# A change to a kernel

A Trainium2 kernel in raw Bass for eight cores. Each change is traced through the code before it is run; then its result is given, and at the end why.

## The inputs

From the reference program:

~~~python
kernel_name = 'mk_sandwich_d1_jaxref_1024_971cbe'
def setup_inputs(seed: int = 0):
    np.random.seed(seed)
    _w = jnp.asarray
    def _L0_attn_setup():
        import jax, jax.numpy as jnp
        import numpy as np
        B, N, D_IN, D_OUT = (4, 2048, 1024, 1024)
        key = jax.random.key(seed)
        k = jax.random.split(key, 6)
        x = jax.random.normal(k[0], (B, N, D_IN), dtype=jnp.float32)
        sc_in = 1.0 / np.sqrt(D_IN)
        sc_out = 1.0 / np.sqrt(D_OUT)
        W_spin = jax.random.uniform(k[1], (D_OUT, D_IN), jnp.float32, -sc_in, sc_in)
        b_spin = jax.random.uniform(k[2], (D_OUT,), jnp.float32, -sc_in, sc_in)
        W_global = jax.random.uniform(k[3], (D_OUT, D_OUT), jnp.float32, -sc_out, sc_out)
        W_J = jax.random.uniform(k[4], (D_OUT, D_OUT), jnp.float32, -sc_out, sc_out)
        beta = jnp.ones((1,), dtype=jnp.float32)
        return {'x': x, 'W_spin': W_spin, 'b_spin': b_spin, 'W_global': W_global, 'W_J': W_J, 'beta': beta}
    _L0_attn_in = _L0_attn_setup()
    def _L0_ffn_setup():
        import jax, jax.numpy as jnp
        import numpy as np
        DIM = 1024
        HIDDEN = 3072
        SCALE = 1.0 / 127.0
        def _dequant(w_int, dtype):
            return w_int.astype(dtype) * jnp.asarray(SCALE, dtype)
        key = jax.random.key(seed)
        k_x, k_g, k_u, k_d = jax.random.split(key, 4)
        x = jax.random.normal(k_x, (4, 2048, DIM), dtype=jnp.float32)
        w_gate = jax.random.randint(k_g, (HIDDEN, DIM), -127, 128, dtype=jnp.int32)
        w_up = jax.random.randint(k_u, (HIDDEN, DIM), -127, 128, dtype=jnp.int32)
        w_down = jax.random.randint(k_d, (DIM, HIDDEN), -127, 128, dtype=jnp.int32)
        return {'x': x, 'w_gate': w_gate, 'w_up': w_up, 'w_down': w_down}
    _L0_ffn_in = _L0_ffn_setup()
    _d = {
        "L0_attn_x": _L0_attn_in["x"],
        "L0_attn_W_spin": _L0_attn_in["W_spin"],
        "L0_attn_b_spin": _L0_attn_in["b_spin"],
        "L0_attn_W_global": _L0_attn_in["W_global"],
        "L0_attn_W_J": _L0_attn_in["W_J"],
        "L0_attn_beta": _L0_attn_in["beta"],
        "L0_ffn_w_gate": _L0_ffn_in["w_gate"],
        "L0_ffn_w_up": _L0_ffn_in["w_up"],
        "L0_ffn_w_down": _L0_ffn_in["w_down"],
    }
    _x0 = _d["L0_attn_x"]
    _d["L0_attn_x"] = jax.random.normal(jax.random.fold_in(jax.random.key(seed), 1), (4, 4096, 1024), dtype=_x0.dtype)
    del _x0
    return _d
~~~

## The kernel

This version passes the check below.

~~~python
import numpy as np
from contextlib import ExitStack
import concourse.bass as bass
import concourse.mybir as mybir
from concourse.bass_utils import run_bass_kernel_spmd
F32 = mybir.dt.float32
BF16 = mybir.dt.bfloat16
I32 = mybir.dt.int32
AF = mybir.ActivationFunctionType
ALU = mybir.AluOpType
AX = mybir.AxisListType
P = 128
N = 4096
T = 2048
D = 1024
H = 3072
KC = D // P
HC = H // P
NT = N // P
NQ = T // P
NBLK = N // 512
EPS = 1e-5
INV32 = 1.0 / 32.0
INV127 = 1.0 / 127.0
RSQRT_MAGIC = float(0x5F3759DF)
KB = 1024
XSLOTS = 8
XAHEAD = 6
PHASE_A = ([("s", 0, 0), ("s", 1, 0), ("s", 0, 1), ("s", 1, 1)]
           + [(kind, b, h) for kind, b in
              [("e", 0), ("e", 1), ("s", 2), ("s", 3), ("s", 4), ("e", 2),
               ("s", 5), ("s", 6), ("s", 7), ("e", 3)] for h in range(2)])
DONE = {(kind, b): 4 * pos + 4 for pos, (kind, b, h) in enumerate(PHASE_A)
        if h == 1}
N_GRP = 4 * len(PHASE_A)
NPT = 8
SCALED_BY = "dpapdaad"
UNITS = ([(0, 0), (0, 1), (0, 2), (1, 0), (1, 1), (1, 2), (0, 3), (1, 3)]
         + [(hb, tb) for hb in range(2, HC) for tb in range(4)])
N_UNIT = len(UNITS)
LAST_UNIT = {hb: max(n for n, u in enumerate(UNITS) if u[0] == hb)
             for hb in range(HC)}
def build_program():
    nc = bass.Bass("TRN2", target_bir_lowering=False)
    x_d = nc.dram_tensor("x", [N, D], F32, kind="ExternalInput").ap()
    wspT_d = nc.dram_tensor("wspT", [D, D], F32, kind="ExternalInput").ap()
    wjT_d = nc.dram_tensor("wjT", [D, D], F32, kind="ExternalInput").ap()
    wglT_d = nc.dram_tensor("wglT", [D, D], F32, kind="ExternalInput").ap()
    bcol_d = nc.dram_tensor("b_col", [P, KC], F32, kind="ExternalInput").ap()
    beta_d = nc.dram_tensor("beta_col", [P, 1], F32, kind="ExternalInput").ap()
    wg_d = nc.dram_tensor("wg", [HC, P, KC, P], I32, kind="ExternalInput").ap()
    wu_d = nc.dram_tensor("wu", [HC, P, KC, P], I32, kind="ExternalInput").ap()
    wdT_d = nc.dram_tensor("wdT", [H, D], I32, kind="ExternalInput").ap()
    out_d = nc.dram_tensor("out", [T, D], F32, kind="ExternalOutput").ap()
    x1_d = nc.dram_tensor("x1_sc", [T, D], F32, kind="ExternalOutput").ap()
    x_t = x_d.rearrange("(k p) d -> k p d", p=P)
    x1_t = x1_d.rearrange("(k p) d -> k p d", p=P)
    out_t = out_d.rearrange("(k p) d -> k p d", p=P)
    wsp_r = wspT_d.rearrange("(j p) d -> p j d", p=P)
    wj_r = wjT_d.rearrange("(j p) d -> p j d", p=P)
    wgl_r = wglT_d.rearrange("(j p) d -> p j d", p=P)
    wd_r = wdT_d.rearrange("(c p) d -> p c d", p=P)
    ctx = ExitStack()
    with ctx:
        def sem(name):
            return ctx.enter_context(nc.semaphore(name))
        def sems(name, n):
            return [sem(f"{name}{i}") for i in range(n)]
        d_x = sems("d_x", XSLOTS)
        d_wa = sems("d_wa", KC)
        d_wb = sems("d_wb", 4)
        d_wj = sems("d_wj", 4)
        d_wgl = sem("d_wgl")
        d_small = sem("d_small")
        d_xnT = sems("d_xnT", XSLOTS)
        d_stok = sems("d_stok", 4)
        d_pT = sems("d_pT", 4)
        d_xn2T = sem("d_xn2T")
        d_xr = sems("d_xr", 2)
        d_x1st = sems("d_x1st", 2)
        d_gu = sems("d_gu", 3)
        d_wd = sem("d_wd")
        d_x1ld = sems("d_x1ld", 4)
        d_out = sems("d_out", 4)
        v_seq = sem("v_seq")
        l_id = sem("l_id")
        v_var0 = sem("v_var0")
        v_rb0 = sem("v_rb0")
        v_xn = sem("v_xn")
        v_mf = sem("v_mf")
        v_g = sem("v_g")
        v_sev = sem("v_sev")
        v_nmax = sem("v_nmax")
        v_z = sem("v_z")
        v_x1 = sem("v_x1")
        v_xn2 = sem("v_xn2")
        v_h = sem("v_h")
        v_var4 = sem("v_var4")
        v_o = sem("v_o")
        a_warm = sem("a_warm")
        a_sd0 = sem("a_sd0")
        a_xn = sem("a_xn")
        l_xn = sem("l_xn")
        a_xnT = sem("a_xnT")
        a_ev = sem("a_ev")
        a_exp = sem("a_exp")
        a_tanh = sem("a_tanh")
        a_silu = sem("a_silu")
        a_sd4 = sem("a_sd4")
        a_out = sem("a_out")
        p_tr = sem("p_tr")
        p_grp = sem("p_grp")
        p_g = sem("p_g")
        p_qk = sem("p_qk")
        p_pv = sem("p_pv")
        p_gate = sem("p_gate")
        p_up = sem("p_up")
        p_dn = sem("p_dn")
        l_sg = sem("l_sg")
        base = (nc.sbuf_base + 31) // 32 * 32
        def at(name, shape, dt, off):
            return nc.alloc_sbuf_tensor_at(name, shape, dt, offset=base + off)
        eT = at("eT", [P, KC, T], BF16, 0)
        xn2T = at("xn2T", [P, KC, T], BF16, 0)
        s_FM = at("s_FM", [P, KC, N], BF16, 32 * KB)
        s_tok = at("s_tok", [P, NT, D], BF16, 96 * KB)
        xs = at("xs", [P, XSLOTS, D], F32, 96 * KB)
        xn = at("xn", [P, XSLOTS, D], BF16, 128 * KB)
        xnT = [at("xnT_0", [P, KC, 512], BF16, 144 * KB),
               at("xnT_1", [P, KC, 512], BF16, 152 * KB),
               at("xnT_2", [P, KC, 512], BF16, 192 * KB)]
        wjT = at("wjT_sb", [P, KC, D], BF16, 160 * KB)
        wspT = at("wspT_sb", [P, KC, D], BF16, 176 * KB)
        wglT = at("wglT_sb", [P, KC, D], BF16, 176 * KB)
        S_sb = at("S_sb", [P, 4, 1024], F32, 160 * KB)
        pT = at("pT", [P, NT, P], BF16, 176 * KB)
        sg = at("sg", [P, D], F32, 184 * KB)
        g_bc = at("g_bc", [P, D], F32, 188 * KB)
        xr = at("xr", [P, 2, D], F32, 192 * KB)
        a_bf = at("a_bf", [P, D], BF16, 200 * KB)
        mf_bc = at("mf_bc", [P, KC, P], BF16, 200 * KB)
        xn2 = at("xn2", [P, D], BF16, 202 * KB)
        ident = at("ident", [P, P], BF16, 202 * KB)
        wgu = at("wgu", [P, 3, 2, KC, P], BF16, 32 * KB)
        silu_b = at("silu_b", [P, 2, 512], F32, 44 * KB)
        h_act = at("h_act", [P, HC, T], BF16, 48 * KB)
        wdT = at("wdT_sb", [P, HC, D], BF16, 144 * KB)
        x1b = at("x1b", [P, 4, D], F32, 0)
        ob = at("ob", [P, 4, D], F32, 16 * KB)
        so = [204 * KB]
        def small(name, n):
            t = at(name, [P, n], F32, so[0])
            so[0] += (4 * n + 31) // 32 * 32
            return t
        b_col = small("b_col_sb", KC)
        beta_col = small("beta_sb", 1)
        eps_col = small("eps_col", 1)
        st6 = small("st6", 48)
        mv0 = small("mv0", 2 * NPT)
        mv = small("mv", 8)
        nw = small("nw", 12)
        sd0 = small("sd0", NPT)
        ri0 = small("ri0", NPT)
        nb0 = small("nb0", NPT)
        racc = small("racc", KC * NBLK)
        mf = small("mf", KC)
        mx = small("mx", 8)
        nmx = small("nmx", 2)
        rs = small("rs", 8)
        rtot = small("rtot", 2)
        rinv = small("rinv", 2)
        c1 = small("c1", NQ)
        mv4 = small("mv4", 4)
        sd4 = small("sd4", 2)
        r4 = small("r4", 2)
        nm4 = small("nm4", 2)
        c4 = small("c4", 2)
        assert base + so[0] <= nc.sbuf_usable_end
        ps = ctx.enter_context(nc.psum_tensor("ps", [P, 8, 512], F32))
        def bank(i):
            return ps[:, i, :]
        def bank2(i):
            return ps[:, i:i + 2, :].rearrange("p a f -> p (a f)")
        def tbank(i):
            return ps[:, i, :].bitcast(BF16)
        def p_view(q):
            return S_sb[:, q, :].bitcast(BF16)[:, 0:1024]
        def scaled(k):
            e = SCALED_BY[k]
            return ({"d": v_xn, "a": a_xn, "p": l_xn}[e],
                    SCALED_BY[:k + 1].count(e))
        ND0 = SCALED_BY.count("d")
        def pv_bank(t):
            return 6 if t < NQ - 1 else 2
        block = ctx.enter_context(nc.Block())
        def sync_prog(sp):
            def xn_transpose(k):
                b = k // 4
                sp.wait_ge(v_xn, ND0 + k - NPT + 1)
                if b >= 3:
                    sp.wait_ge(p_grp, DONE[("s", b - 3)])
                sp.dma_start_transpose(
                    out=xnT[b % 3][:, :, (k % 4) * P:(k % 4 + 1) * P],
                    in_=xn[:, k % XSLOTS, :]).then_inc(d_xnT[k % XSLOTS], 16)
            def x_load(k):
                old = k - XSLOTS
                if old >= NPT:
                    sp.wait_ge(v_xn, ND0 + old - NPT + 1)
                else:
                    sp.wait_ge(*scaled(old))
                sp.dma_start(out=xs[:, k % XSLOTS, :], in_=x_t[k]
                             ).then_inc(d_x[k % XSLOTS], 16)
            sp.wait_ge(d_wj[1], 16)
            for k in range(NPT, NPT + XAHEAD):
                x_load(k)
            for k in range(NPT, NT):
                xn_transpose(k)
                if k + XAHEAD < NT:
                    x_load(k + XAHEAD)
            for g in range(4):
                sp.wait_ge(a_ev, DONE[("s", 2 * g + 1)])
                if g == 0:
                    sp.wait_ge(v_xn, ND0 + NT - NPT)
                    sp.wait_ge(a_xn, SCALED_BY.count("a"))
                    sp.wait_ge(l_xn, SCALED_BY.count("p"))
                if g == 2:
                    sp.wait_ge(p_tr, NPT)
                    for i in range(XSLOTS):
                        sp.wait_ge(d_xnT[i], 16 * (NT // XSLOTS - 1))
                if g == 3:
                    sp.wait_ge(p_grp, DONE[("s", 7)])
                for j in range(KC):
                    sp.dma_start_transpose(
                        out=s_tok[:, 8 * g:8 * g + 8, j * P:(j + 1) * P],
                        in_=s_FM[:, j, g * 1024:(g + 1) * 1024]
                        ).then_inc(d_stok[g], 16)
            for t in range(NQ + 2):
                u = t - 2
                for q in range(4):
                    if t < NQ:
                        sp.wait_ge(a_exp, 4 * t + q + 1)
                        if t == 0:
                            sp.wait_ge(p_g, 1)
                        else:
                            sp.wait_ge(p_pv, 4 * (t - 1) + q + 1)
                        sp.dma_start_transpose(
                            out=pT[:, 8 * q:8 * q + 8, :], in_=p_view(q)
                            ).then_inc(d_pT[q], 16)
                    if q == 1 and u >= 0:
                        sp.wait_ge(v_xn2, u + 1)
                        sp.wait_ge(p_qk, 4 * (u + 1))
                        sp.dma_start_transpose(
                            out=xn2T[:, :, u * P:(u + 1) * P], in_=xn2[:]
                            ).then_inc(d_xn2T, 16)
            def x1_load(t):
                if t < 4:
                    sp.wait_ge(p_up, N_UNIT)
                    sp.wait_ge(d_x1st[t % 2], 16 * (NQ // 2))
                else:
                    sp.wait_ge(v_o, t - 3)
                sp.dma_start(out=x1b[:, t % 4, :], in_=x1_t[t]
                             ).then_inc(d_x1ld[t % 4], 16)
            for t in range(4):
                x1_load(t)
            for t in range(NQ):
                if t + 4 < NQ:
                    x1_load(t + 4)
                if t < NQ - 1:
                    sp.wait_ge(a_out, t + 1)
                    sp.dma_start(out=out_t[t], in_=ob[:, t % 4, :]
                                 ).then_inc(d_out[t % 4], 16)
            for nb in range(2):
                sp.wait_ge(a_out, NQ + nb)
                sp.dma_start(out=out_t[NQ - 1][:, nb * 512:(nb + 1) * 512],
                             in_=ob[:, 3, nb * 512:(nb + 1) * 512]
                             ).then_inc(d_out[3], 16)
            for i in range(4):
                sp.wait_ge(d_out[i], 16 * (NQ // 4) + (16 if i == 3 else 0))
            for i in range(2):
                sp.wait_ge(d_x1st[i], 16 * (NQ // 2))
        def pool_prog(gp):
            gp.dma_start(out=b_col[:], in_=bcol_d).then_inc(d_small, 16)
            gp.dma_start(out=beta_col[:], in_=beta_d).then_inc(d_small, 16)
            gp.memset(ident[:], 1.0).then_inc(l_id, 1)
            gp.wait_ge(l_id, 1)
            gp.affine_select(out=ident[:], in_=ident[:], pattern=[[-1, P]],
                             compare_op=ALU.is_equal, fill=0.0, base=0,
                             channel_multiplier=1).then_inc(l_id, 1)
            for k in range(NPT):
                if SCALED_BY[k] == "p":
                    gp.wait_ge(v_rb0, k + 1)
                    gp.tensor_scalar(out=xn[:, k, :], in0=xs[:, k, :],
                                     scalar1=mv0[:, 2 * k:2 * k + 1],
                                     scalar2=ri0[:, k:k + 1],
                                     op0=ALU.subtract, op1=ALU.mult
                                     ).then_inc(l_xn, 1)
            gp.wait_ge(d_x[6], 16)
            for j in range(KC):
                gp.dma_start(out=wspT[:, j, 0:512], in_=wsp_r[:, j, 0:512]
                             ).then_inc(d_wa[j], 16)
            for i in range(4):
                gp.dma_start(out=wspT[:, 2 * i:2 * i + 2, 512:1024],
                             in_=wsp_r[:, 2 * i:2 * i + 2, 512:1024]
                             ).then_inc(d_wb[i], 16)
            for i in range(4):
                gp.dma_start(out=wjT[:, 2 * i:2 * i + 2, :],
                             in_=wj_r[:, 2 * i:2 * i + 2, :]
                             ).then_inc(d_wj[i], 16)
            gp.wait_ge(p_grp, DONE[("s", 7)])
            for i in range(4):
                gp.dma_start(out=wglT[:, 2 * i:2 * i + 2, :],
                             in_=wgl_r[:, 2 * i:2 * i + 2, :]
                             ).then_inc(d_wgl, 16)
            for t in range(2):
                gp.dma_start(out=xr[:, t, :], in_=x_t[t]).then_inc(d_xr[t], 16)
            gp.wait_ge(v_g, 1)
            for t in range(1, NQ + 2):
                if t - 1 < NQ:
                    gp.wait_ge(d_stok[(t - 1) // 8], 128)
                    if t >= 2:
                        gp.wait_ge(a_tanh, t - 1)
                    gp.tensor_tensor(out=sg[:], in0=s_tok[:, t - 1, :],
                                     in1=g_bc[:], op=ALU.add
                                     ).then_inc(l_sg, 1)
                if t == NQ:
                    gp.wait_ge(p_qk, 4 * NQ)
                    gp.wait_ge(d_pT[3], 16 * NQ)
                    for hb in range(3):
                        gp.dma_start(out=wgu[:, hb, 0], in_=wg_d[hb]
                                     ).then_inc(d_gu[hb], 16)
                        gp.dma_start(out=wgu[:, hb, 1], in_=wu_d[hb]
                                     ).then_inc(d_gu[hb], 16)
                u = t - 2
                if u >= 0:
                    gp.wait_ge(v_x1, u + 1)
                    gp.dma_start(out=x1_t[u], in_=xr[:, u % 2, :]
                                 ).then_inc(d_x1st[u % 2], 16)
                    if t < NQ:
                        gp.wait_ge(d_x1st[t % 2], 16 * (t // 2))
                        gp.wait_ge(v_xn2, u + 1)
                        gp.dma_start(out=xr[:, t % 2, :], in_=x_t[t]
                                     ).then_inc(d_xr[t % 2], 16)
            gp.wait_ge(a_tanh, NQ)
            for hb in range(3, HC):
                gp.wait_ge(p_up, LAST_UNIT[hb - 3] + 1)
                gp.dma_start(out=wgu[:, hb % 3, 0], in_=wg_d[hb]
                             ).then_inc(d_gu[hb % 3], 16)
                gp.dma_start(out=wgu[:, hb % 3, 1], in_=wu_d[hb]
                             ).then_inc(d_gu[hb % 3], 16)
                if 6 <= hb < 18 and hb % 2 == 0:
                    i = (hb - 6) // 2
                    gp.dma_start(out=wdT[:, 4 * i:4 * i + 4, :],
                                 in_=wd_r[:, 4 * i:4 * i + 4, :]
                                 ).then_inc(d_wd, 16)
        def pe_prog(pe):
            def tile_transposes(k):
                pe.wait_ge(*scaled(k))
                for j in range(KC):
                    tr = pe.transpose(tbank(k)[:, j * P:(j + 1) * P],
                                      xn[:, k, j * P:(j + 1) * P], ident[:])
                tr.then_inc(p_tr, 1)
            pe.wait_ge(l_id, 2)
            for k in range(4):
                tile_transposes(k)
            for pos, (kind, b, h) in enumerate(PHASE_A):
                w = wspT if kind == "s" else wjT
                b0 = 4 * (pos % 2)
                def moving(i):
                    if kind == "s":
                        return xnT[b % 3][:, i, :]
                    return s_FM[:, i, b * 512:(b + 1) * 512]
                if kind == "s" and b < 2:
                    pe.wait_ge(a_xnT, 4 * b + 4)
                elif kind == "s":
                    for k in range(4 * b, 4 * b + 4):
                        pe.wait_ge(d_xnT[k % XSLOTS], 16 * (k // XSLOTS))
                else:
                    pe.wait_ge(a_ev, DONE[("s", b)])
                if (kind, b, h) in (("s", 0, 0), ("s", 0, 1), ("e", 0, 0)):
                    if pos >= 2:
                        pe.wait_ge(a_ev, 4 * (pos - 1))
                    for i in range(KC):
                        if kind == "s" and h == 0:
                            pe.wait_ge(d_wa[i], 16)
                        elif kind == "s":
                            pe.wait_ge(d_wb[i // 2], 16)
                        else:
                            pe.wait_ge(d_wj[i // 2], 16)
                        for c in range(4):
                            o = (4 * h + c) * P
                            mm = pe.matmul(bank(b0 + c), w[:, i, o:o + P],
                                           moving(i), start=(i == 0),
                                           stop=(i == KC - 1))
                            if i == KC - 1:
                                mm.then_inc(p_grp, 1)
                        if pos == 0 and i < 4:
                            tile_transposes(4 + i)
                    continue
                for c in range(4):
                    o = (4 * h + c) * P
                    if pos >= 2:
                        pe.wait_ge(a_ev, 4 * (pos - 2) + c + 1)
                    for i in range(KC):
                        mm = pe.matmul(bank(b0 + c), w[:, i, o:o + P],
                                       moving(i), start=(i == 0),
                                       stop=(i == KC - 1))
                    mm.then_inc(p_grp, 1)
            def scores(t):
                for q in range(4):
                    n = 4 * t + q
                    slot = n % 3
                    if n < 3:
                        pe.wait_ge(a_ev, N_GRP - 8 + 2 * slot + 2)
                    else:
                        pe.wait_ge(v_sev, n - 2)
                    for half in range(2):
                        m0 = q * 1024 + half * 512
                        for j in range(KC):
                            mm = pe.matmul(bank(2 * slot + half),
                                           eT[:, j, t * P:(t + 1) * P],
                                           s_FM[:, j, m0:m0 + 512],
                                           start=(j == 0), stop=(j == KC - 1))
                    mm.then_inc(p_qk, 1)
            def values(t):
                for q in range(4):
                    if t == 0:
                        pe.wait_ge(d_stok[q], 128)
                        if q == 0:
                            pe.wait_ge(v_g, 1)
                    elif q == 0 and t < NQ - 1:
                        pe.wait_ge(v_z, t)
                    elif q == 0:
                        pe.wait_ge(v_sev, 4 * NQ)
                    pe.wait_ge(d_pT[q], 16 * (t + 1))
                    for nb in range(2):
                        for m in range(8 * q, 8 * q + 8):
                            mm = pe.matmul(bank(pv_bank(t) + nb), pT[:, m, :],
                                           s_tok[:, m, nb * 512:(nb + 1) * 512],
                                           start=(m == 0), stop=(m == NT - 1))
                    mm.then_inc(p_pv, 1)
            scores(0)
            pe.wait_ge(d_wgl, 64)
            pe.wait_ge(v_mf, 1)
            pe.wait_ge(a_ev, N_GRP)
            for nb in range(2):
                for j in range(KC):
                    mm = pe.matmul(bank(6 + nb), mf_bc[:, j, :],
                                   wglT[:, j, nb * 512:(nb + 1) * 512],
                                   start=(j == 0), stop=(j == KC - 1))
            mm.then_inc(p_g, 1)
            for t in range(1, NQ):
                scores(t)
                values(t - 1)
            values(NQ - 1)
            for n, (hb, tb) in enumerate(UNITS):
                pe.wait_ge(d_gu[hb % 3], 32 * (hb // 3 + 1))
                pe.wait_ge(d_xn2T, 16 * (4 * tb + 4))
                if n < 2:
                    pe.wait_ge(v_sev, 4 * NQ)
                elif n < 4:
                    pe.wait_ge(v_z, NQ)
                else:
                    pe.wait_ge(a_silu, n - 3)
                for j in range(KC):
                    mm = pe.matmul(bank(n % 4), wgu[:, hb % 3, 0, j, :],
                                   xn2T[:, j, tb * 512:(tb + 1) * 512],
                                   start=(j == 0), stop=(j == KC - 1))
                mm.then_inc(p_gate, 1)
                if n >= 4:
                    pe.wait_ge(v_h, n - 3)
                for j in range(KC):
                    mm = pe.matmul(bank(4 + n % 4), wgu[:, hb % 3, 1, j, :],
                                   xn2T[:, j, tb * 512:(tb + 1) * 512],
                                   start=(j == 0), stop=(j == KC - 1))
                mm.then_inc(p_up, 1)
            pe.wait_ge(d_wd, 16 * 6)
            for t in range(NQ):
                slot = t % 4
                if t % 4 == 0:
                    pe.wait_ge(v_h, N_UNIT - 4 + t // 4 + 1)
                if t == 0:
                    pe.wait_ge(a_silu, N_UNIT - 2)
                elif t == 1:
                    pe.wait_ge(a_silu, N_UNIT)
                elif t == 2:
                    pe.wait_ge(v_h, N_UNIT - 2)
                elif t == 3:
                    pe.wait_ge(v_h, N_UNIT)
                else:
                    pe.wait_ge(v_o, t - 3)
                for nb in range(2):
                    for c in range(HC):
                        mm = pe.matmul(bank(2 * slot + nb),
                                       h_act[:, c, t * P:(t + 1) * P],
                                       wdT[:, c, nb * 512:(nb + 1) * 512],
                                       start=(c == 0), stop=(c == HC - 1))
                    mm.then_inc(p_dn, 1)
        def act_prog(s):
            for k in range(XSLOTS):
                s.dma_start(out=xs[:, k, :], in_=x_t[k]).then_inc(d_x[k], 16)
            s.wait_ge(v_seq, 1)
            s.activation(out=sd0[:, 0:1], in_=eps_col[:], func=AF.Sqrt
                         ).then_inc(a_warm, 1)
            s.wait_ge(a_warm, 1)
            def xnT_copy(k):
                s.wait_ge(p_tr, k + 1)
                s.copy(out=xnT[k // 4][:, :, (k % 4) * P:(k % 4 + 1) * P],
                       in_=tbank(k).rearrange("p (j f) -> p j f", f=P)
                       ).then_inc(a_xnT, 1)
            for k in range(NPT):
                s.wait_ge(v_var0, k + 1)
                s.activation(out=sd0[:, k:k + 1], in_=mv0[:, 2 * k + 1:2 * k + 2],
                             func=AF.Sqrt, bias=eps_col[:]).then_inc(a_sd0, 1)
                if SCALED_BY[k] == "a":
                    s.wait_ge(v_rb0, k + 1)
                    s.activation(out=xn[:, k, :], in_=xs[:, k, :],
                                 func=AF.Identity, bias=nb0[:, k:k + 1],
                                 scale=ri0[:, k:k + 1]).then_inc(a_xn, 1)
                if k >= 1:
                    xnT_copy(k - 1)
            xnT_copy(NPT - 1)
            s.wait_ge(d_small, 32)
            for pos, (kind, b, h) in enumerate(PHASE_A):
                for c4_ in range(4):
                    c = 4 * h + c4_
                    src = bank(4 * (pos % 2) + c4_)
                    s.wait_ge(p_grp, 4 * pos + c4_ + 1)
                    if kind == "s":
                        s.activation(out=s_FM[:, c, b * 512:(b + 1) * 512],
                                     in_=src, func=AF.Identity,
                                     bias=b_col[:, c:c + 1], scale=1.0,
                                     accum_out=racc[:, c * NBLK + b:
                                                    c * NBLK + b + 1]
                                     ).then_inc(a_ev, 1)
                    else:
                        s.copy(out=eT[:, c, b * 512:(b + 1) * 512],
                               in_=src).then_inc(a_ev, 1)
            for t in range(NQ + 2):
                u = t - 2
                if u >= 0:
                    s.wait_ge(v_z, u + 1)
                    if u >= 1:
                        s.wait_ge(v_x1, u)
                    s.activation(out=a_bf[:], in_=sg[:], func=AF.Tanh,
                                 scale=beta_col[:]).then_inc(a_tanh, 1)
                if t < NQ:
                    s.wait_ge(v_nmax, t + 1)
                    for q in range(4):
                        s.activation(out=p_view(q), in_=S_sb[:, q, :],
                                     func=AF.Exp,
                                     bias=nmx[:, t % 2:t % 2 + 1], scale=1.0,
                                     accum_out=rs[:, 4 * (t % 2) + q:
                                                  4 * (t % 2) + q + 1]
                                     ).then_inc(a_exp, 1)
            for n in range(N_UNIT):
                s.wait_ge(p_gate, n + 1)
                if n == 0:
                    s.wait_ge(p_qk, 4 * NQ)
                if n >= 2:
                    s.wait_ge(v_h, n - 1)
                s.activation(out=silu_b[:, n % 2, :], in_=bank(n % 4),
                             func=AF.Silu).then_inc(a_silu, 1)
            for t in range(NQ):
                par = t % 2
                s.wait_ge(v_var4, t + 1)
                if t >= 2:
                    s.wait_ge(v_o, t - 1)
                s.activation(out=sd4[:, par:par + 1],
                             in_=mv4[:, 2 * par + 1:2 * par + 2],
                             func=AF.Sqrt, bias=eps_col[:]).then_inc(a_sd4, 1)
                parts = [(0, 1024)] if t < NQ - 1 else [(0, 512), (512, 1024)]
                for i, (f0, f1) in enumerate(parts):
                    s.wait_ge(v_o, t + i + 1)
                    s.activation(out=ob[:, t % 4, f0:f1],
                                 in_=ob[:, t % 4, f0:f1], func=AF.Identity,
                                 bias=c4[:, par:par + 1], scale=1.0
                                 ).then_inc(a_out, 1)
        def vec_prog(v):
            seq = [0]
            def mark(i):
                i.then_inc(v_seq, 1)
                seq[0] += 1
            def settle():
                v.wait_ge(v_seq, seq[0])
            def rsqrt(y, var, m, sq):
                w, yi, wi = nw[:, 0:sq], y.bitcast(I32), None
                h = nw[:, 4:4 + sq]
                mark(v.tensor_scalar(out=w, in0=var, scalar1=EPS, scalar2=m,
                                     op0=ALU.add, op1=ALU.mult))
                settle()
                wi = w.bitcast(I32)
                mark(v.tensor_scalar(out=yi, in0=wi, scalar1=1, scalar2=None,
                                     op0=ALU.logical_shift_right))
                settle()
                mark(v.tensor_scalar(out=yi, in0=yi, scalar1=-1.0,
                                     scalar2=RSQRT_MAGIC, op0=ALU.mult,
                                     op1=ALU.add))
                settle()
                for _ in range(3):
                    mark(v.tensor_tensor(out=h, in0=y, in1=y, op=ALU.mult))
                    settle()
                    mark(v.scalar_tensor_tensor(out=h, in0=h, scalar=-0.5,
                                                in1=w, op0=ALU.mult,
                                                op1=ALU.mult))
                    settle()
                    mark(v.scalar_tensor_tensor(out=y, in0=h, scalar=1.5,
                                                in1=y, op0=ALU.add,
                                                op1=ALU.mult))
                    settle()
            mark(v.memset(eps_col[:], EPS))
            def stats0(k):
                o = 12 * (k % 4)
                v.wait_ge(d_x[k], 16)
                v.bn_stats(out=st6[:, o:o + 6], in_=xs[:, k, 0:512])
                mark(v.bn_stats(out=st6[:, o + 6:o + 12],
                                in_=xs[:, k, 512:1024]))
                settle()
                v.bn_aggr(out=mv0[:, 2 * k:2 * k + 2],
                          in_=st6[:, o:o + 12]).then_inc(v_var0, 1)
            def scale0(k):
                v.wait_ge(a_sd0, k + 1)
                mark(v.reciprocal(out=ri0[:, k:k + 1], in_=sd0[:, k:k + 1]))
                settle()
                v.scalar_tensor_tensor(out=nb0[:, k:k + 1],
                                       in0=mv0[:, 2 * k:2 * k + 1],
                                       scalar=-1.0, in1=ri0[:, k:k + 1],
                                       op0=ALU.mult, op1=ALU.mult
                                       ).then_inc(v_rb0, 1)
                if SCALED_BY[k] == "d":
                    v.tensor_scalar(out=xn[:, k, :], in0=xs[:, k, :],
                                    scalar1=mv0[:, 2 * k:2 * k + 1],
                                    scalar2=ri0[:, k:k + 1],
                                    op0=ALU.subtract, op1=ALU.mult
                                    ).then_inc(v_xn, 1)
            stats0(0)
            for k in range(1, NPT):
                stats0(k)
                scale0(k - 1)
            scale0(NPT - 1)
            v.wait_ge(v_var0, NPT)
            for b in range(NPT // 4, NBLK):
                for i in range(4):
                    k = 4 * b + i
                    slot = k % XSLOTS
                    v.wait_ge(d_x[slot], 16 * (k // XSLOTS + 1))
                    v.bn_stats(out=st6[:, 12 * i:12 * i + 6],
                               in_=xs[:, slot, 0:512])
                    mark(v.bn_stats(out=st6[:, 12 * i + 6:12 * i + 12],
                                    in_=xs[:, slot, 512:1024]))
                    settle()
                    mark(v.bn_aggr(out=mv[:, 2 * i:2 * i + 2],
                                   in_=st6[:, 12 * i:12 * i + 12]))
                settle()
                var = mv[:].rearrange("p (i c) -> p i c", c=2)[:, :, 1]
                rsqrt(nw[:, 8:12], var, 1.0, 4)
                for i in range(4):
                    k = 4 * b + i
                    slot = k % XSLOTS
                    if k < 2 * XSLOTS:
                        v.wait_ge(p_tr, slot + 1)
                    else:
                        v.wait_ge(d_xnT[slot], 16 * (k // XSLOTS - 1))
                    v.tensor_scalar(out=xn[:, slot, :], in0=xs[:, slot, :],
                                    scalar1=mv[:, 2 * i:2 * i + 1],
                                    scalar2=nw[:, 8 + i:9 + i],
                                    op0=ALU.subtract, op1=ALU.mult
                                    ).then_inc(v_xn, 1)
                v.wait_ge(v_xn, ND0 + 4 * b + 4 - NPT)
            v.wait_ge(a_ev, DONE[("s", 7)])
            mark(v.tensor_reduce(
                out=mf[:], in_=racc[:].rearrange("p (c b) -> p c b", b=NBLK),
                op=ALU.add, axis=AX.X))
            settle()
            v.tensor_scalar(out=mf_bc[:],
                            in0=mf[:].unsqueeze(2).to_broadcast([P, KC, P]),
                            scalar1=1.0 / N, scalar2=None, op0=ALU.mult
                            ).then_inc(v_mf, 1)
            def scores_out(t, q):
                n = 4 * t + q
                v.wait_ge(p_qk, n + 1)
                if t >= 1:
                    v.wait_ge(d_pT[q], 16 * t)
                v.tensor_scalar(out=S_sb[:, q, :], in0=bank2(2 * (n % 3)),
                                scalar1=INV32, scalar2=None, op0=ALU.mult,
                                op1=ALU.max,
                                accum_out=mx[:, 4 * (t % 2) + q:
                                             4 * (t % 2) + q + 1]
                                ).then_inc(v_sev, 1)
            def row_max(t):
                v.wait_ge(v_sev, 4 * t + 4)
                v.tensor_reduce(out=nmx[:, t % 2:t % 2 + 1],
                                in_=mx[:, 4 * (t % 2):4 * (t % 2) + 4],
                                op=ALU.max, axis=AX.X, negate=True
                                ).then_inc(v_nmax, 1)
            def row_sum(t):
                c = slice(t % 2, t % 2 + 1)
                v.wait_ge(a_exp, 4 * t + 4)
                mark(v.tensor_reduce(out=rtot[:, c],
                                     in_=rs[:, 4 * (t % 2):4 * (t % 2) + 4],
                                     op=ALU.add, axis=AX.X))
                settle()
                mark(v.reciprocal(out=rinv[:, c], in_=rtot[:, c]))
            def field(u):
                settle()
                v.wait_ge(p_pv, 4 * u + 4)
                v.wait_ge(l_sg, u + 1)
                v.scalar_tensor_tensor(out=sg[:], in0=bank2(pv_bank(u)),
                                       scalar=rinv[:, u % 2:u % 2 + 1],
                                       in1=sg[:], op0=ALU.mult, op1=ALU.add
                                       ).then_inc(v_z, 1)
            def stats(src, o):
                v.bn_stats(out=st6[:, o:o + 6], in_=src[:, 0:512])
                mark(v.bn_stats(out=st6[:, o + 6:o + 12],
                                in_=src[:, 512:1024]))
                settle()
                mark(v.bn_aggr(out=mv[:, o // 6:o // 6 + 2],
                               in_=st6[:, o:o + 12]))
                settle()
            def ln1_stats(u):
                v.wait_ge(a_tanh, u + 1)
                stats(a_bf, 0)
            def ln1_apply(u):
                rsqrt(nw[:, 8:9], mv[:, 1:2], 1.0, 1)
                v.wait_ge(d_xr[u % 2], 16 * (u // 2 + 1))
                v.scalar_tensor_tensor(out=xr[:, u % 2, :], in0=a_bf[:],
                                       scalar=nw[:, 8:9],
                                       in1=xr[:, u % 2, :],
                                       op0=ALU.mult, op1=ALU.add
                                       ).then_inc(v_x1, 1)
                mark(v.scalar_tensor_tensor(out=c1[:, u:u + 1],
                                            in0=mv[:, 0:1], scalar=-1.0,
                                            in1=nw[:, 8:9], op0=ALU.mult,
                                            op1=ALU.mult))
            def ln2_stats(u):
                v.wait_ge(v_x1, u + 1)
                stats(xr[:, u % 2, :], 12)
            def ln2_apply(u):
                rsqrt(nw[:, 9:10], mv[:, 3:4], 127.0 * 127.0, 1)
                if u >= 1:
                    v.wait_ge(d_xn2T, 16 * u)
                v.tensor_scalar(out=xn2[:], in0=xr[:, u % 2, :],
                                scalar1=mv[:, 2:3], scalar2=nw[:, 9:10],
                                op0=ALU.subtract, op1=ALU.mult
                                ).then_inc(v_xn2, 1)
            def h_mul(n):
                hb, tb = UNITS[n]
                v.wait_ge(a_silu, n + 1)
                v.wait_ge(p_up, n + 1)
                v.scalar_tensor_tensor(
                    out=h_act[:, hb, tb * 512:(tb + 1) * 512],
                    in0=silu_b[:, n % 2, :], scalar=INV127,
                    in1=bank(4 + n % 4), op0=ALU.mult, op1=ALU.mult
                    ).then_inc(v_h, 1)
            for t in range(NQ + 1):
                u = t - 2
                if u >= 0:
                    field(u)
                if t < NQ:
                    scores_out(t, 0)
                if u >= 0:
                    ln1_stats(u)
                if t < NQ:
                    scores_out(t, 1)
                if u >= 0:
                    ln1_apply(u)
                if t < NQ:
                    scores_out(t, 2)
                if u >= 0:
                    ln2_stats(u)
                if t < NQ:
                    scores_out(t, 3)
                    row_max(t)
                if t == 0:
                    v.wait_ge(p_g, 1)
                    v.tensor_copy(out=g_bc[:], in_=bank2(6)).then_inc(v_g, 1)
                if u >= 0:
                    ln2_apply(u)
                if t < NQ:
                    row_sum(t)
            u = NQ - 1
            field(u)
            ln1_stats(u)
            ln1_apply(u)
            h_mul(0)
            ln2_stats(u)
            h_mul(1)
            ln2_apply(u)
            for n in range(2, N_UNIT):
                h_mul(n)
            for t in range(NQ):
                par = t % 2
                slot = t % 4
                o = 24 * par
                v.wait_ge(p_dn, 2 * t + 1)
                v.bn_stats(out=st6[:, o:o + 6], in_=bank(2 * slot))
                v.wait_ge(p_dn, 2 * t + 2)
                mark(v.bn_stats(out=st6[:, o + 6:o + 12],
                                in_=bank(2 * slot + 1)))
                settle()
                v.bn_aggr(out=mv4[:, 2 * par:2 * par + 2],
                          in_=st6[:, o:o + 12]).then_inc(v_var4, 1)
                v.wait_ge(v_var4, t + 1)
                mark(v.tensor_scalar(out=nm4[:, par:par + 1],
                                     in0=mv4[:, 2 * par:2 * par + 1],
                                     scalar1=-1.0, scalar2=None,
                                     op0=ALU.mult))
                v.wait_ge(a_sd4, t + 1)
                mark(v.reciprocal(out=r4[:, par:par + 1],
                                  in_=sd4[:, par:par + 1]))
                settle()
                if t >= 2:
                    v.wait_ge(a_out, t - 1)
                mark(v.scalar_tensor_tensor(out=c4[:, par:par + 1],
                                            in0=r4[:, par:par + 1],
                                            scalar=nm4[:, par:par + 1],
                                            in1=c1[:, t:t + 1],
                                            op0=ALU.mult, op1=ALU.add))
                settle()
                v.wait_ge(d_x1ld[slot], 16 * (t // 4 + 1))
                if t >= 4:
                    v.wait_ge(d_out[slot], 16 * (t // 4))
                parts = [(0, 1024)] if t < NQ - 1 else [(0, 512), (512, 1024)]
                for f0, f1 in parts:
                    v.scalar_tensor_tensor(out=ob[:, slot, f0:f1],
                                           in0=bank2(2 * slot)[:, f0:f1],
                                           scalar=r4[:, par:par + 1],
                                           in1=x1b[:, slot, f0:f1],
                                           op0=ALU.mult, op1=ALU.add
                                           ).then_inc(v_o, 1)
        block.sync(sync_prog)
        block.gpsimd(pool_prog)
        block.tensor(pe_prog)
        block.scalar(act_prog)
        block.vector(vec_prog)
    return nc
_NC_CACHE = None
def _get_nc():
    global _NC_CACHE
    if _NC_CACHE is None:
        _NC_CACHE = build_program()
    return _NC_CACHE
def kernel(L0_attn_x, L0_attn_W_spin, L0_attn_b_spin, L0_attn_W_global,
           L0_attn_W_J, L0_attn_beta, L0_ffn_w_gate, L0_ffn_w_up,
           L0_ffn_w_down):
    x = np.asarray(L0_attn_x, np.float32)
    wsp = np.asarray(L0_attn_W_spin, np.float32)
    bsp = np.asarray(L0_attn_b_spin, np.float32)
    wgl = np.asarray(L0_attn_W_global, np.float32)
    wj = np.asarray(L0_attn_W_J, np.float32)
    beta = np.asarray(L0_attn_beta, np.float32).reshape(-1)[0]
    wg = np.asarray(L0_ffn_w_gate, np.int32)
    wu = np.asarray(L0_ffn_w_up, np.int32)
    wd = np.asarray(L0_ffn_w_down, np.int32)
    wspT = np.ascontiguousarray(wsp.T)
    wjT = np.ascontiguousarray(wj.T)
    wglT = np.ascontiguousarray(wgl.T)
    wg_l = np.ascontiguousarray(
        wg.reshape(HC, P, KC, P).transpose(0, 3, 2, 1))
    wu_l = np.ascontiguousarray(
        wu.reshape(HC, P, KC, P).transpose(0, 3, 2, 1))
    wdT = np.ascontiguousarray(wd.T)
    b_col = np.ascontiguousarray(bsp.reshape(KC, P).T)
    beta_col = np.full((P, 1), beta, np.float32)
    in_maps = []
    for c in range(8):
        b, h = c // 2, c % 2
        xp = np.ascontiguousarray(
            np.concatenate([x[b, h * T:(h + 1) * T],
                            x[b, (1 - h) * T:(2 - h) * T]], 0))
        in_maps.append({
            "x": xp, "wspT": wspT, "wjT": wjT, "wglT": wglT,
            "b_col": b_col, "beta_col": beta_col,
            "wg": wg_l, "wu": wu_l, "wdT": wdT,
        })
    nc = _get_nc()
    res = run_bass_kernel_spmd(nc, in_maps, core_ids=list(range(8)))
    out = np.empty((4, N, D), np.float32)
    for c in range(8):
        b, h = c // 2, c % 2
        out[b, h * T:(h + 1) * T] = res.results[c]["out"]
    return out
~~~

## The check

Each version is built for the chip and then run in the instruction-level simulator with its race detector on. The run must end, and the outputs must be finite and agree with the reference within bounds. A version can fail by a data race, a semaphore race, a deadlock, NaN or inf, wrong values, a read of memory that it has not written, or a refusal by the build. The simulator fills memory that was never written with NaN and refuses most reads of bytes that still belong to an earlier tile. The race detector takes semaphore waits and drains, with what follows from them, as order. Queue order serves between TensorE's matmuls and transposes, except in the row-tile case below; on another engine it does not order a compute instruction's write after an earlier compute instruction's read, whatever the distance. It also counts as data races, when nothing orders them, two engines on one PSUM bank and 32-partition quadrant, reads included; two matmuls from different row tiles of one tiling mode into one bank and quadrant; and two Pool instructions in which different Q7 cores both read or both write the same 16 partitions, the cores being counted from each operand's start partition. A wait on an engine's compute instruction covers its earlier compute instructions. Most reads of SBUF or PSUM bytes last written under another tensor's name are refused, padding included.

## Change 1, to the kernel above

~~~diff
--- before.py
+++ after.py
@@ -34,7 +34,7 @@
         if h == 1}
 N_GRP = 4 * len(PHASE_A)
 NPT = 8
-SCALED_BY = "dpapdaad"
+SCALED_BY = "dadaadad"
 UNITS = ([(0, 0), (0, 1), (0, 2), (1, 0), (1, 1), (1, 2), (0, 3), (1, 3)]
          + [(hb, tb) for hb in range(2, HC) for tb in range(4)])
 N_UNIT = len(UNITS)
@@ -96,11 +96,12 @@
         v_xn2 = sem("v_xn2")
         v_h = sem("v_h")
         v_var4 = sem("v_var4")
+        v_c4 = sem("v_c4")
         v_o = sem("v_o")
+        a_h2 = sem("a_h2")
         a_warm = sem("a_warm")
         a_sd0 = sem("a_sd0")
         a_xn = sem("a_xn")
-        l_xn = sem("l_xn")
         a_xnT = sem("a_xnT")
         a_ev = sem("a_ev")
         a_exp = sem("a_exp")
@@ -187,8 +188,7 @@
             return S_sb[:, q, :].bitcast(BF16)[:, 0:1024]
         def scaled(k):
             e = SCALED_BY[k]
-            return ({"d": v_xn, "a": a_xn, "p": l_xn}[e],
-                    SCALED_BY[:k + 1].count(e))
+            return ({"d": v_xn, "a": a_xn}[e], SCALED_BY[:k + 1].count(e))
         ND0 = SCALED_BY.count("d")
         def pv_bank(t):
             return 6 if t < NQ - 1 else 2
@@ -222,7 +222,6 @@
                 if g == 0:
                     sp.wait_ge(v_xn, ND0 + NT - NPT)
                     sp.wait_ge(a_xn, SCALED_BY.count("a"))
-                    sp.wait_ge(l_xn, SCALED_BY.count("p"))
                 if g == 2:
                     sp.wait_ge(p_tr, NPT)
                     for i in range(XSLOTS):
@@ -269,11 +268,9 @@
                     sp.wait_ge(a_out, t + 1)
                     sp.dma_start(out=out_t[t], in_=ob[:, t % 4, :]
                                  ).then_inc(d_out[t % 4], 16)
-            for nb in range(2):
-                sp.wait_ge(a_out, NQ + nb)
-                sp.dma_start(out=out_t[NQ - 1][:, nb * 512:(nb + 1) * 512],
-                             in_=ob[:, 3, nb * 512:(nb + 1) * 512]
-                             ).then_inc(d_out[3], 16)
+            sp.wait_ge(v_o, NQ + 1)
+            sp.dma_start(out=out_t[NQ - 1][:, 512:D], in_=ob[:, 3, 512:D]
+                         ).then_inc(d_out[3], 16)
             for i in range(4):
                 sp.wait_ge(d_out[i], 16 * (NQ // 4) + (16 if i == 3 else 0))
             for i in range(2):
@@ -286,15 +283,7 @@
             gp.affine_select(out=ident[:], in_=ident[:], pattern=[[-1, P]],
                              compare_op=ALU.is_equal, fill=0.0, base=0,
                              channel_multiplier=1).then_inc(l_id, 1)
-            for k in range(NPT):
-                if SCALED_BY[k] == "p":
-                    gp.wait_ge(v_rb0, k + 1)
-                    gp.tensor_scalar(out=xn[:, k, :], in0=xs[:, k, :],
-                                     scalar1=mv0[:, 2 * k:2 * k + 1],
-                                     scalar2=ri0[:, k:k + 1],
-                                     op0=ALU.subtract, op1=ALU.mult
-                                     ).then_inc(l_xn, 1)
-            gp.wait_ge(d_x[6], 16)
+            gp.wait_ge(d_x[4], 16)
             for j in range(KC):
                 gp.dma_start(out=wspT[:, j, 0:512], in_=wsp_r[:, j, 0:512]
                              ).then_inc(d_wa[j], 16)
@@ -507,10 +496,15 @@
                 s.copy(out=xnT[k // 4][:, :, (k % 4) * P:(k % 4 + 1) * P],
                        in_=tbank(k).rearrange("p (j f) -> p j f", f=P)
                        ).then_inc(a_xnT, 1)
+            def sqrt0(k):
+                s.wait_ge(v_var0, k + 1)
+                s.activation(out=sd0[:, k:k + 1],
+                             in_=mv0[:, 2 * k + 1:2 * k + 2],
+                             func=AF.Sqrt, bias=eps_col[:]).then_inc(a_sd0, 1)
+            sqrt0(0)
             for k in range(NPT):
-                s.wait_ge(v_var0, k + 1)
-                s.activation(out=sd0[:, k:k + 1], in_=mv0[:, 2 * k + 1:2 * k + 2],
-                             func=AF.Sqrt, bias=eps_col[:]).then_inc(a_sd0, 1)
+                if k + 1 < NPT:
+                    sqrt0(k + 1)
                 if SCALED_BY[k] == "a":
                     s.wait_ge(v_rb0, k + 1)
                     s.activation(out=xn[:, k, :], in_=xs[:, k, :],
@@ -568,13 +562,19 @@
                 s.activation(out=sd4[:, par:par + 1],
                              in_=mv4[:, 2 * par + 1:2 * par + 2],
                              func=AF.Sqrt, bias=eps_col[:]).then_inc(a_sd4, 1)
-                parts = [(0, 1024)] if t < NQ - 1 else [(0, 512), (512, 1024)]
-                for i, (f0, f1) in enumerate(parts):
-                    s.wait_ge(v_o, t + i + 1)
-                    s.activation(out=ob[:, t % 4, f0:f1],
-                                 in_=ob[:, t % 4, f0:f1], func=AF.Identity,
-                                 bias=c4[:, par:par + 1], scale=1.0
-                                 ).then_inc(a_out, 1)
+                f1 = D if t < NQ - 1 else 512
+                if t == NQ - 1:
+                    s.wait_ge(v_c4, NQ)
+                    s.activation(out=ob[:, 3, 512:D], in_=bank(7),
+                                 func=AF.Identity, bias=c4[:, par:par + 1],
+                                 scale=r4[:, par:par + 1]).then_inc(a_h2, 1)
+                s.wait_ge(v_o, t + 1)
+                s.activation(out=ob[:, t % 4, 0:f1], in_=ob[:, t % 4, 0:f1],
+                             func=AF.Identity, bias=c4[:, par:par + 1],
+                             scale=1.0).then_inc(a_out, 1)
+            s.wait_ge(a_out, NQ)
+            s.dma_start(out=out_t[NQ - 1][:, 0:512], in_=ob[:, 3, 0:512]
+                        ).then_inc(d_out[3], 16)
         def vec_prog(v):
             seq = [0]
             def mark(i):
@@ -810,23 +810,25 @@
                 settle()
                 if t >= 2:
                     v.wait_ge(a_out, t - 1)
-                mark(v.scalar_tensor_tensor(out=c4[:, par:par + 1],
-                                            in0=r4[:, par:par + 1],
-                                            scalar=nm4[:, par:par + 1],
-                                            in1=c1[:, t:t + 1],
-                                            op0=ALU.mult, op1=ALU.add))
-                settle()
+                v.scalar_tensor_tensor(out=c4[:, par:par + 1],
+                                       in0=r4[:, par:par + 1],
+                                       scalar=nm4[:, par:par + 1],
+                                       in1=c1[:, t:t + 1], op0=ALU.mult,
+                                       op1=ALU.add).then_inc(v_c4, 1)
                 v.wait_ge(d_x1ld[slot], 16 * (t // 4 + 1))
                 if t >= 4:
                     v.wait_ge(d_out[slot], 16 * (t // 4))
-                parts = [(0, 1024)] if t < NQ - 1 else [(0, 512), (512, 1024)]
-                for f0, f1 in parts:
-                    v.scalar_tensor_tensor(out=ob[:, slot, f0:f1],
-                                           in0=bank2(2 * slot)[:, f0:f1],
-                                           scalar=r4[:, par:par + 1],
-                                           in1=x1b[:, slot, f0:f1],
-                                           op0=ALU.mult, op1=ALU.add
-                                           ).then_inc(v_o, 1)
+                f1 = D if t < NQ - 1 else 512
+                v.scalar_tensor_tensor(out=ob[:, slot, 0:f1],
+                                       in0=bank2(2 * slot)[:, 0:f1],
+                                       scalar=r4[:, par:par + 1],
+                                       in1=x1b[:, slot, 0:f1],
+                                       op0=ALU.mult, op1=ALU.add
+                                       ).then_inc(v_o, 1)
+            v.wait_ge(a_h2, 1)
+            v.tensor_tensor(out=ob[:, 3, 512:D], in0=ob[:, 3, 512:D],
+                            in1=x1b[:, 3, 512:D], op=ALU.add
+                            ).then_inc(v_o, 1)
         block.sync(sync_prog)
         block.gpsimd(pool_prog)
         block.tensor(pe_prog)
~~~

### Trace

1. The hunks in order.
- `SCALED_BY` becomes "dadaadad": owners of `xn[:, k]`, and `ND0`.
- Semaphores `v_c4` and `a_h2` are added, `l_xn` removed; `scaled` loses "p".
- SP's g == 0 wait on `l_xn` goes.
- SP's tail: one DMA for `ob[:, 3, 512:D]` after `v_o` 17, where two DMAs followed `a_out`.
- Pool: its `tensor_scalar` loop goes, and the weight gate moves from `d_x[6]` to `d_x[4]`.
- ACT's start: `sqrt0(k + 1)` runs ahead of scaling k.
- ACT's tail: at t = 15, bank 7 goes to `ob[:, 3, 512:D]` after `v_c4` 16, the lower half follows, and ACT issues the lower DMA.
- DVE's tail: c4 increments `v_c4` with no settle; one `ob` write per t; a final `tensor_tensor` after `a_h2`.

2. Counts. "d" stands at 0, 2, 5, 7, so `ND0` is 4; "a" stands at 1, 3, 4, 6, so 4. `scaled(0..7)` gives v_xn 1, a_xn 1, v_xn 2, a_xn 2, a_xn 3, v_xn 3, a_xn 4, v_xn 4, matching both engines' program order. Tile 8 takes v_xn to 5, and `xn_transpose(8)` waits for 4 + 8 - 8 + 1 = 5. Tile 31 gives 28, and g == 0 waits for 4 + 32 - 8 = 28. No Pool instruction reads `xs` any more, so the missing `l_xn` wait protects nothing.

3. Does refilling `xs` still follow the `bn_stats` reads? `x_load(12)` waits for a_xn 3. ACT's scale of tile 4 waited for `v_rb0` 5, which comes after `stats0(4)` on DVE. Ordered.

4. Can ACT's early square root deadlock? ACT does sqrt0(0), then sqrt0(1) on `v_var0` 2. DVE runs stats0(0), stats0(1), then scale0(0) on `a_sd0` 1, already given. At k = 3, sqrt0(4) needs `v_var0` 5, reached after scale0(2) on `a_sd0` 3. Then `v_rb0` 4 needs scale0(3), whose `a_sd0` 4 is given. At k = 5, `xnT_copy(4)` needs `p_tr` 5; PE has passed `a_xnT` 4 and reached `tile_transposes(4)` inside position 0, needing a_xn 3 and `d_wa[0]`. At k = 7 there is no sqrt0(8). Everything advances.

5. DVE reuse at the start: `stats0(4)` overwrites `st6[:, 0:12]`, read by the aggregation of tile 0. It comes after `a_sd0` 3, and `sqrt0` follows `v_var0` for its own tile. The read is finished.

6. Pool's gate: can another increment meet `d_x[4]` 16? The second one comes from `x_load(12)`, behind SP's `d_wj[1]` wait, and that DMA is issued after Pool's gate. One increment only. The weights land at 160–192 KB, clear of `xs` (96–128) and `xn` (128–144).

7. The missing settle after c4. The next DVE instruction reads `r4`, settled before c4. At t + 2 `nm4[par]` is rewritten after `v_var4` t + 3, an increment later on DVE that covers the old c4 read. `r4[par]` is covered alike. For t < 15 ACT reads c4 after `v_o` t + 1, whose instruction follows c4. The rewrite of c4 waits for `a_out` t - 1, so ACT has read c4(t - 2). These close.

8. PSUM at t = 15: slot 3, banks 6 and 7. `v_c4` 16 follows DVE's `p_dn` 32 wait and the settled `bn_stats` of `bank(7)`. DVE's remaining read is `bank2(6)[:, 0:512]`, bank 6 alone, while ACT reads bank 7. The Trainium skill's PSUM page puts collisions at one bank and quadrant, so different banks do not collide. PE has no later matmul. An ACT read of fp32 PSUM with `[P, 1]` scale and bias into SBUF is a legal form.

9. Who still uses `ob[:, 3, 512:D]` when ACT writes it at t = 15? Slot 3 held tiles 3, 7, 11. For tile 11, SP waits for `a_out` 12 and issues `sp.dma_start(out=out_t[t], in_=ob[:, t % 4, :])`, reading all of slot 3 and bringing `d_out[3]` to 48. The DVE writer waits with `v.wait_ge(d_out[slot], 16 * (t // 4))`, here 48. That line stands after the c4 instruction that increments `v_c4`. ACT's new write waits for `v_c4` 16 alone, so it does not inherit the wait.

10. Could another path carry it? ACT's waits at t = 15 are `v_var4` 16, `v_o` 14 and `v_c4` 16. Before DVE's c4(15), the newest `d_out` wait is t = 14's, on `d_out[2]` 48, the DMA of tile 10. `d_out[3]` was last waited at t = 11, for 32, which is tile 7. `d_x1ld[3]` 64 is also waited after c4, and `x1_load(15)` is issued before the tile 11 store anyway. `a_out` 14 reaches DVE, but that is ACT's compute and not the store's completion. PE waits on no `d_out`. `d_out[0]` at 64 and `d_out[1]` at 64 are awaited only at SP's end. Nothing proves that the tile 11 store has finished reading. The Trainium skill's DMA page names the completion semaphore as the order an author has. ACT's write and the store's read share `ob[:, 3, 512:1024]`, unordered: a data race.

11. The remaining tail. ACT's lower half follows `v_o` 16, which DVE gives after `d_out[3]` 48, so that half is safe. The final add waits for `a_h2`, touches columns 512 to 1023, and its `x1b` read follows `d_x1ld[3]`. It gives `v_o` 17, and SP stores. ACT's own store waits for `a_out` 16. `d_out[3]` ends at 48 + 32 = 80, equal to the last wait. Its 48 wait cannot be met by the final stores, since both follow that wait. No deadlock appears.

12. Weighing. The start, counts, banks and arithmetic hold: r4·bank + c4, plus x1b, is the same formula. In simulated time the tile 11 store is probably over by tile 15, so values would likely be right. The missing order exists on every schedule, however, and a detector that counts only waits and drains, with what follows from them, should report it: ACT's write of `ob[:, 3, 512:D]` against the DMA read of tile 11. The forecast is a data race.

Verdict before the run: it fails with a data race (chance of passing: 6 in 100).

### Result

The version failed with a data race.

~~~text
RaceCondition: Single-core race (core 0)
WRITE(ob_69) without proper synchronization with prior op READ(ob_69) that updates d_out3 to 48, but this WRITE only waited on d_out3 >= 32. The prior op is SDMA packets on HWDGE queue of SP (qSPDynamicHW) engines 0,1,2,3,4,5,6,7,8,9,10,11,12,13,14,15 (#187 on engine 0).
Prior Instruction I-560 :  SP DMACopy out=[dt.float32@out_set+1441792:[[1024, 128], [1, 1024]]] in=[dt.float32@ob_69_set+3072:[[4096, 128], [1, 1024]]] queue=qSPDynamicHW mode=Copy oob_is_err=True cce_op=AluOpType.bypass single_packet=False ant_dge_precooked=True  update:S[d_out3]+=16
Current Instruction I-7472 : ACT Activation out=[dt.float32@ob_69_set+3584:[[4096, 128], [1, 512]]] in=[dt.float32@ps_set+3584:[[4096, 128], [1, 512]], dt.float32@c4_92_set+1:[[2, 128], [1, 1]], dt.float32@r4_90_set+1:[[2, 128], [1, 1]], 0] func=ActivationFunctionType.Identity  update:S[a_h2]++1
~~~

## Trying a fix

Steps 9 and 10 found this fault. The READ updating `d_out3` to 48 is tile 11's SP store; the WRITE is ACT's activation incrementing `a_h2`, which inherits only 32. ACT needs its own wait for 48, leaving `v_c4` early on DVE.

~~~diff
--- before.py
+++ after.py
@@ -566,4 +566,5 @@
                 if t == NQ - 1:
                     s.wait_ge(v_c4, NQ)
+                    s.wait_ge(d_out[3], 16 * (NQ // 4 - 1))
                     s.activation(out=ob[:, 3, 512:D], in_=bank(7),
                                  func=AF.Identity, bias=c4[:, par:par + 1],
~~~

The added wait is for 16 * 3 = 48, so tiles 3, 7 and 11 have been read before ACT writes. Tile 11's store needs only `a_out` 12, so no cycle arises. ACT's own final store follows the wait in its program, and SP's follows `v_o` 17, itself behind `a_h2`; neither can disturb 48. The remaining risk is a hidden fault in the last add or its counts, which looks small. Chance of passing: 93 in 100.

The patched version passed the check.

The pass confirms that the new wait removes the reported race and that no second fault hid behind it under the checker; the patched version was not run on a chip. The patch cures the fault and keeps the whole change. It gives up only the chance for ACT's upper half to start before tile 11's store completes. DVE's own wait, moved before its c4 instruction, is another place, not run.

## Why change 1 failed

The deciding rule rests on the Trainium skill's DMA page, which names the completion semaphore as the order an author has: an engine's later write is ordered after a DMA's read once the DMA's full completion increment has been waited for, on that engine or on a chain of waits that leads to it, and here nothing else ordered the two. In the kernel before the change, the first write of each `ob` part was DVE's, behind the `d_out` wait, and ACT followed through `v_o`.

On a chip a late store would send new bytes into tile 11's rows. The hazard is real there, though the distance of four tiles makes it unlikely to show; not run.

The trace in hindsight. The forecast of a data race was right, and by the real cause. Steps 9 and 10 decided it, the first by the place of DVE's wait, the second by closing the other paths. The patched version, which differs from the failing one by one ACT wait, also supports the closings in steps 2 to 8 and 11 under the checker: the counts, the earlier square roots, the Pool gate, the c4 reads without a settle, the separate banks, the final add and the total of 80 on `d_out[3]`. Whether values would have come out right in the failing version, as step 12 supposed, is not run.

To carry over. When the first write of a reused buffer moves to another engine and is gated by a new, earlier semaphore, check that the wait for the DMA still reading that buffer stands before the instruction that increments that semaphore, stands on the new writer itself, or reaches the writer through another chain of waits.
